# A change to a kernel

A Trainium2 kernel in raw Bass. Each change is traced through the code before it is run; then its result is given, and at the end why.

## The inputs

The reference program's inputs, by name, type and shape:

~~~text
L0_attn_x: float32 [2, 1024, 128]
L0_attn_w_down_q: float32 [64, 128]
L0_attn_w_down_kv: float32 [64, 128]
L0_attn_w_up_q: float32 [1024, 64]
L0_attn_w_up_k: float32 [1024, 64]
L0_attn_w_up_v: float32 [1024, 64]
L0_attn_w_out: float32 [128, 1024]
L0_attn_ln_scale: float32 [128]
L0_attn_ln_bias: float32 [128]
L0_ffn_gate_w: float32 [128, 8]
L0_ffn_gate_b: float32 [8]
L0_ffn_w1: float32 [8, 128, 512]
L0_ffn_b1: float32 [8, 512]
L0_ffn_w2: float32 [8, 512, 128]
L0_ffn_b2: float32 [8, 128]
L0_c: float32 [2, 128]
L0_wmod: float32 [128, 768]
~~~

## The kernel

This version passes the check below. Parts that the changes do not touch are left out, as marked.

~~~python
from contextlib import ExitStack
import numpy as np
import concourse.bass as bass
from concourse import mybir
ALU = mybir.AluOpType
ACT = mybir.ActivationFunctionType
AX = mybir.AxisListType
F32 = mybir.dt.float32
F32R = mybir.dt.float32r
I32 = mybir.dt.int32
P = 128
B, S, D = 2, 1024, 128
# ... lines 13 to 21 left out
E, F = 8, 512
NSL = TB + E - 1
GS = 3
NY = 16
NR = 4
NI = 10
NG = B * NSL // GS
NA = NG // B
FOLD = H // 2 * D + F // P + D
WROW = F + F // P + D
PAD = 4
ROW = D + PAD + D
# ... lines 34 to 36 left out
def ge(eng, sem, value):
    if value > 0:
        eng.wait_ge(sem, value)
def build(nc, t, out):
    ctx = ExitStack()
    with ctx:
# ... lines 43 to 48 left out
        h0_row = sb("h0", [P, NT, ROW])
        h0 = h0_row[:, :, 0:D]
        x_sb = h0_row[:, :, D + PAD:ROW]
# ... lines 52 to 63 left out
        mod = sb("mod", [P, B, 6, D])
# ... lines 65 to 80 left out
        w2_all = big[:, 0:F * E].rearrange("p (e n) -> p e n", e=E)
# ... lines 82 to 101 left out
        xs_row = sb("xs_row", [P, 2, GS, ROW])
# ... lines 103 to 106 left out
        xs_dram = [nc.dram_tensor(f"xs_dram{b}", [NSL * P, ROW], F32, kind="Internal").ap() for b in range(B)]
# ... lines 108 to 120 left out
        ring += [p_flat[:, n * WROW:(n + 1) * WROW] for n in range(NI - 6)]
        w1_sb = [r[:, 0:F] for r in ring]
        b1_sb = [r[:, F:F + F // P] for r in ring]
        b2_sb = [r[:, F + F // P:WROW] for r in ring]
        ys = [c_all[:].rearrange("p t d -> p (t d)")[:, n * D:(n + 1) * D] for n in range(8)]
        ys += [p_flat[:, (NI - 6) * WROW + n * D:(NI - 6) * WROW + (n + 1) * D] for n in range(NY - 8)]
        xT = [moe[:, n, :] for n in range(2)]
        xs = [xs_row[:, n, :, :] for n in range(2)]
        xs += [hT[:, n * GS * ROW:(n + 1) * GS * ROW].rearrange("p (t d) -> p t d", d=ROW) for n in range(2)]
# ... lines 130 to 133 left out
        zero = sb("zero", [P, D + PAD])
        tri = sb("tri", [P, P])
        ones_sq = sb("ones_sq", [P, P])
# ... lines 137 to 153 left out
        signals = {
            "cond_exp": "exp(-c) is there (scalar)",
            "cond_wide": "silu(c) as equal columns (vector)",
            "mod_product": "a part of the modulations is in PSUM (tensor)",
            "mod_copied": "and in SBUF (scalar)",
            "mod_scales": "1 is added to the scales (vector)",
            "gates": "the gates are kept away from zero (vector)",
            "residual": "a batch's x has its gated first block input (gpsimd)",
            "g_product": "half of the folded output weights is in PSUM (tensor)",
            "g_copied": "and in SBUF (scalar)",
            "g_gated": "one batch's, times its gate (gpsimd)",
            "var_ready": "variances of a batch's tokens, before the attention (vector)",
            "dev_ready": "their roots (scalar)",
            "inv_ready": "the inverse roots of batch 1's and its shifts (vector)",
# ... lines 168 to 171 left out
            "tile_norm_1": "the same for batch 1 (scalar)",
            "features_T": "four tiles transposed (tensor)",
            "features": "and scaled and biased in SBUF (scalar)",
            "latent_product": "a part of the latents (tensor)",
            "latent_hi": "its upper bits (scalar)",
            "latent_lo": "its lower bits (batch 0: vector, batch 1: gpsimd)",
            "latent_copied": "batch 1: the whole of it is in SBUF (scalar)",
            "value_product": "a batch's latents with tokens on partitions (tensor)",
            "values": "and in SBUF (scalar)",
# ... lines 181 to 184 left out
            "weights_split": "a step of the split of a pair's up projections (gpsimd)",
            "up_product": "a part of q or k and its swapped twin are in PSUM (tensor)",
            "turned": "a product with cos or sin (vector)",
            "swapped": "its halves of 32 rows changed places, in SBUF (scalar)",
            "rotated": "their sum: a part of the rotated q or k, in PSUM (vector)",
            "upper": "its upper bits (scalar)",
            "lower": "its lower bits; its banks are free (vector)",
            "up_copied": "pair 1: a part and its twin are in SBUF (scalar)",
            "pool_turned": "pair 1: a product with cos or sin (gpsimd)",
            "pool_rotated": "pair 1: their sum (gpsimd)",
            "pool_upper": "pair 1: its upper bits (scalar)",
            "pool_lower": "pair 1: its lower bits (gpsimd)",
            "max_product": "both heads' scores of 128 queries for the maxima (tensor)",
            "max_reduced": "their rows' maxima (vector)",
            "max_row": "both heads' maxima of half the queries, negated (vector)",
            "scores": "both heads' scores of a step, less the maximum (tensor)",
            "probs": "their probabilities (scalar)",
            "sums": "values times a step's probabilities, both heads (tensor)",
            "added": "a step is in the sums of probabilities (gpsimd)",
            "den_product": "a pair's denominators; half of the last pair's (tensor)",
            "den_read": "and read (scalar)",
            "den_columns": "half of the last pair's, queries on partitions (tensor)",
            "inverses": "denominators inverted (vector)",
            "sums_copied": "latent sums of half a pair are in SBUF (scalar)",
            "divided": "and divided (vector)",
            "out_product": "half a pair's share of the output (tensor)",
            "out_added": "and added to x (vector)",
            "var2_ready": "variances of batch 0's sums, then of batch 1's by halves (vector)",
            "inv2_step": "a step of batch 0's inverse roots (gpsimd)",
            "inv2_ready": "the inverse roots, batch 0's with their shifts (gpsimd)",
            "norm2_rows": "batch 0's sums normalised (scalar)",
            "norm2_scaled": "and scaled (gpsimd)",
            "norm2": "second block input: batch 0's (gpsimd), then batch 1's by halves (vector)",
            "norm2_T": "half of it transposed (tensor)",
            "norm2_features": "and in SBUF (scalar)",
            "logit_product": "a batch's logits (tensor)",
            "logits": "biased, less their maximum (vector)",
            "logit_exp": "their exponentials (scalar)",
            "counts": "running counts of the experts' tokens (vector)",
            "counts_before": "summed over partitions (tensor)",
            "weighted": "a batch's tokens times their score (vector)",
            "slots": "first a batch's slots, then its tiles' experts (vector)",
            "slots_T": "a tile of slots transposed (tensor)",
            "slots_in": "and in SBUF (scalar)",
# ... lines 229 to 236 stand in the diff
        c_in, wmod_in, lns_in, down_in, rot_in, vo_in, gatew_in = [
            sem(n) for n in ("c_in", "wmod_in", "lns_in", "down_in", "rot_in", "vo_in", "gatew_in")]
        x_in = [sem(f"x_in{b}") for b in range(B)]
        up_in = sem("up_in")
        row_placed = [sem(f"row_placed{n}") for n in range(2)]
        den_cols_in, inv_out, inv_in = sem("den_cols_in"), sem("inv_out"), sem("inv_in")
        mod_col_in = sem("mod_col_in")
        zeros_out, scattered = sem("zeros_out"), sem("scattered")
        group_in = [sem(f"group_in{n}") for n in range(NR)]
        weights_in = sem("weights_in")
        expert_in = [sem(f"expert_in{n}") for n in range(NI)]
        tile_in = sem("tile_in")
        placed = [sem(f"placed{n}") for n in range(NY)]
        block = ctx.enter_context(nc.Block())
        LAST = NPAIR - 1
        def n_step(p, st):
            return NSTEP * p + st + 1
        def n_add(p, st):
            half, kt = divmod(st, TB)
            return 2 * (TB - 1) * p + (TB - 1) * half + max(kt, 1)
        def wait_adds(eng, p, st):
            eng.wait_ge(s["added"], n_add(p, st))
        def n_part(p, half):
            return 2 * p + half + 1
        def n_den(p, half=0):
            return p + 1 + (half if p == LAST else 0)
        def buf(p, half):
            return 2 if half else p % 2
        def quarter(j):
            return slice(32 * j, 32 * j + 32)
        def n_unit(q, u):
            return 4 * (q == 1) + u + 1 if q < 2 else 4 * (q - 1) + u + 1
        def n_up(q, u):
            return n_unit(q, u) + (4 if q >= 2 else 0)
        def uppers(q, n):
            return (s["pool_upper"], n - 4) if q == 1 else (s["upper"], n)
        def lowers(q):
            return (s["pool_lower"], 4) if q == 1 else (s["lower"], all_units(q))
        def all_units(q):
            return n_unit(q, 3)
        def n_swap(q, u):
            return 4 * (q - 2) + u + 1
        def unit_columns(q, u):
            w, half = UNITS[u]
            return w, slice(half * HALF, (half + 1) * HALF)
        def units_of_max(q, n):
            qt, kh = max_tile(n)
            return n_unit(q, max(UNITS.index((0, qt // 4)), UNITS.index((1, kh))))
        def max_tile(n):
# ... lines 286 to 292 stand in the diff
        V_BANK = [ps_m[:, 0, :], ps_m[:, 0, :]]
        U_BANKS = [(ps_s[:, 0, :], ps_s[:, 1, :]), (ps_s[:, 2, :], ps_s[:, 3, :]), (ps_m[:, 0, :], ps_m[:, 1, :]), (ps_o[:], ps_x[:])]
        def unit_banks(q, u):
            return U_BANKS[u] if q < 2 else (ps_x[:], tmp)
        last_banks = [(ps_m[:, 0, :], ps_x[:]), (ps_x[:], ps_m[:, 1, :])]
        Y_BANK = [ps_s[:, 3, :], ps_o[:], ps_x[:]]
        logit_bank = [ps_x[:], ps_m[:, 0, :]]
        count_bank = [ps_x[:], ps_m[:, 1, :]]
        def max_banks(q, n):
            return ps_s[:, 2 * (n % 2):2 * (n % 2) + 2, :] if q == 0 else ps_m[:]
        @block.tensor
        def _(pe):
            pe.wait_ge(s["cond_wide"], 1)
            pe.wait_ge(wmod_in, 16)
            for b in range(B):
                for n in range(2):
                    nc.tensor.matmul(ps_s[:, 2 * b + n, 0:3 * D], c_rep[:, b, :], wmod_sb[:, n * 3 * D:(n + 1) * 3 * D],
                                     start=True, stop=True).then_inc(s["mod_product"], 1)
            def folded():
                pe.wait_ge(vo_in, 32)
                for n, bank in enumerate((ps_m[:, 1, :], ps_o[:])):
                    for j in range(4):
                        for h in range(2):
                            head = 2 * (4 * n + j) + h
                            ins = nc.tensor.matmul(bank[64 * h:64 * h + 64, j * P:(j + 1) * P], wuv_sb[:, head, :],
                                                   wo_sb[:, head, :], start=True, stop=True)
# ... lines 319 to 358 left out
            def maxima(q, n):
# ... lines 360 to 363 left out
                ge(pe, s["max_reduced"], n - 1 if q == 0 else NMAX * q + n)
# ... lines 365 to 369 left out
            def score(p, st):
# ... lines 371 to 373 left out
                ge(pe, s["probs"], n_step(p, st) - 2)
# ... lines 375 to 393 left out
            def pv(p, st):
                half, kt = divmod(st, TB)
                pe.wait_ge(s["probs"], n_step(p, st))
                if kt == 0:
                    ge(pe, s["sums_copied"], 2 * p + half)
# ... lines 399 to 417 left out
            def den_columns(half):
                pe.wait_ge(s["den_read"], n_den(LAST, half))
                ge(pe, s["out_added"], n_part(LAST, 0) if half else 0)
# ... lines 421 to 435 left out
            def outputs(p, half, bank):
# ... lines 437 to 475 left out
            def h2_features(b, g):
                pe.wait_ge(s["norm2"], g + 2 if b else 1)
                bank = ps_m[:, g, :] if b else ps_x[:]
                if b == 0:
                    pe.wait_ge(*lowers(LAST))
                    ge(pe, s["norm2_features"], g)
# ... lines 482 to 493 left out
            def counts_before(b):
# ... lines 495 to 497 left out
                nc.tensor.matmul(count_bank[b][:, E:2 * E], ones_sq[:], last_tile, start=True, stop=True).then_inc(s["counts_before"], 1)
            for p in range(NPAIR):
                for g in range(NGRP):
# ... lines 501 to 523 left out
                    if p == LAST:
# ... lines 525 to 530 left out
                        if g == 5:
                            outputs(p - 1, 0, ps_s[:, 3, :])
                            outputs(p - 1, 1, ps_x[:])
# ... lines 534 to 536 left out
                    elif p > 0:
# ... lines 538 to 541 left out
                        if g == 4:
                            outputs(p - 1, 0, ps_s[:, 3, :])
                        if g == 6:
                            outputs(p - 1, 1, ps_s[:, 3, :])
            pe.wait_ge(s["probs"], NSTEP * NPAIR)
            den_steps(NSTEP - 2)
            pv(LAST, NSTEP - 2)
            pv(LAST, NSTEP - 1)
            den_columns(1)
            def slots_T(i, k):
                g = k // GS
                if k == NA * GS:
                    pe.wait_ge(tile_in, 16)
                elif k % GS == 0 or k == NA * GS + 1:
                    pe.wait_ge(group_in[g % NR], 16 * (g // NR + 1))
                ge(pe, s["slots_in"], k)
                nc.tensor.transpose(ps_s[:, 2, 0:P], xs[g % NR][:, k % GS, 0:D], ident[:]).then_inc(s["slots_T"], 1)
            expert = {}
            def up_e(i, k):
                if k % (NA * GS) == 0:
                    pe.wait_ge(s["slots"], 2 * (k // (NA * GS)) + 2)
                    pe.wait_ge(weights_in, 16 * E)
                expert[k] = pe.value_load(eid[0:1, k:k + 1], min_val=0, max_val=E - 1)
                pe.wait_ge(s["slots_in"], k + 1)
                pe.wait_ge(expert_in[i], 16 * (k // NI + 1))
                ge(pe, s["hidden"], k - 1)
                for c in range(4):
                    ins = nc.tensor.matmul(ps_s[:, i % 2, c * P:(c + 1) * P], w1_sb[i][:, c * P:(c + 1) * P], xT[i % 2],
                                           start=True, stop=True)
# ... lines 571 to 583 stand in the diff
            for k in range(NG * GS):
                up_e(k % NI, k)
                if k == T_LOG[1]:
                    logits(1, (1,))
                if k + 1 < NG * GS and k + 1 != NA * GS:
                    slots_T((k + 1) % NI, k + 1)
                if k and k != NA * GS:
                    down_e((k - 1) % NI, k - 1)
                if k == NA * GS - 1:
                    down_e(k % NI, k)
                    slots_T((k + 1) % NI, k + 1)
                if k in T_FEAT:
                    h2_features(1, T_FEAT.index(k))
                if k == T_LOG[0]:
                    logits(1, (0,))
                if k == T_CN:
                    counts_before(1)
            down_e((NG * GS - 1) % NI, NG * GS - 1)
        @block.scalar
        def _(act):
            act.wait_ge(c_in, 16)
            nc.scalar.activation(c_e[:, 0, :], c_col[:], ACT.Exp, scale=-1.0).then_inc(s["cond_exp"], 1)
            def root(n):
                act.wait_ge(s["var_ready"], n)
                ts = slice(0, TB) if n <= 2 else slice(TB, NT)
                nc.scalar.activation(sd[:, 1, ts], sd[:, 0, ts], ACT.Sqrt).then_inc(s["dev_ready"], 1)
            root(1)
            for n in range(4):
                act.wait_ge(s["mod_product"], n + 1)
                dst = mod[:, n // 2, 3 * (n % 2):3 * (n % 2) + 3, :].rearrange("p a d -> p (a d)")
                nc.scalar.copy(dst, ps_s[:, n, 0:3 * D]).then_inc(s["mod_copied"], 1)
# ... lines 615 to 623 left out
            def folded_out():
                for n, bank in enumerate((ps_m[:, 1, :], ps_o[:])):
                    act.wait_ge(s["g_product"], n + 1)
                    nc.scalar.copy(g_raw[:, n * HALF:(n + 1) * HALF], bank).then_inc(s["g_copied"], 1)
# ... lines 628 to 633 left out
            def latent_upper(n):
# ... lines 635 to 637 left out
                nc.scalar.copy((cq, ck)[w][:, c:c + HALF], C_BANK[n]).then_inc(s["latent_hi"], 1)
                if n >= 4:
                    nc.scalar.copy(latent_raw[n - 4], C_BANK[n][64:128, :]).then_inc(s["latent_copied"], 1)
            def values_out(b):
                act.wait_ge(s["value_product"], b + 1)
                nc.scalar.copy(c_all[:, TB * b:TB * b + TB, :].rearrange("p a l -> p (a l)"), V_BANK[b]).then_inc(s["values"], 1)
            def upper(q, u):
# ... lines 645 to 648 left out
                nc.scalar.copy(hi_of[w][:, q % 3, c], unit_banks(q, u)[0]).then_inc(s["upper"], 1)
            def swap(q, u):
                act.wait_ge(s["up_product"], n_up(q, u))
                act.wait_ge(s["rotated"], n_unit(q, u) - 1)
                for j in range(4):
                    ins = nc.scalar.copy(tmp[quarter(j), :], ps_x[quarter(j ^ 1), :])
# ... lines 655 to 664 left out
            def o_out(p, half):
                act.wait_ge(s["sums"], NSTEP * p + TB * half + TB)
                ge(act, s["out_product"], n_part(p, half) - (2 if half else 4))
                nc.scalar.copy(ou[:, buf(p, half), :], ps_o[:]).then_inc(s["sums_copied"], 1)
            def den_out(p, bank, half=0):
                act.wait_ge(s["den_product"], n_den(p, half))
                ge(act, den_cols_in, 64 * p)
                ge(act, s["den_columns"], half)
                nc.scalar.copy(den[:], bank).then_inc(s["den_read"], 1)
# ... lines 674 to 677 left out
            def up_copy(u):
                act.wait_ge(s["up_product"], n_unit(1, u))
                straight, swapped = unit_banks(1, u)
                nc.scalar.copy(turn_a[u], straight)
                nc.scalar.copy(turn_b[u], swapped).then_inc(s["up_copied"], 1)
            def upper_1(u):
                w, c = unit_columns(1, u)
                act.wait_ge(s["pool_rotated"], u + 1)
                nc.scalar.copy(hi_of[w][:, 1, c], turn_a[u]).then_inc(s["pool_upper"], 1)
# ... lines 687 to 709 left out
            def h2_rows(tiles):
                act.wait_ge(s["inv2_ready"], 1)
                for k in tiles:
# ... lines 713 to 715 left out
            def h2T_out(b, g):
# ... lines 717 to 721 left out
                else:
                    ins = nc.scalar.copy(to, ps_m[:, g, :] if b else ps_x[:])
# ... lines 724 to 738 left out
                    expo(p, 2 * g + 1)
                    if g % 2 and p + 2 <= LAST:
                        swap(p + 2, g // 2)
                    if g == 0 and p > 0:
                        o_out(p - 1, 1)
                    if g == 4:
                        o_out(p, 0)
                    if p == HP + 2 and g in (3, 4, 5, 6):
                        h2_rows(range(2 * g - 6, 2 * g - 4))
                    if p == LAST - 1 and g in (2, 3):
                        h2T_out(0, g - 2)
                    if p == LAST and g == 0:
                        exp_logits(0)
            den_out(LAST, ps_m[:, 1, :], 1)
            o_out(LAST, 1)
            def hidden(i, k):
                act.wait_ge(s["hidden_product"], k + 1)
                ge(act, s["y_product"], k - 1)
                for c in range(4):
                    ins = nc.scalar.activation(hid[i % 2][:, c * P:(c + 1) * P], ps_s[:, i % 2, c * P:(c + 1) * P], ACT.Relu,
                                               bias=b1_sb[i][:, c:c + 1])
                ins.then_inc(s["hidden"], 1)
            def slots_out(i, k):
                act.wait_ge(s["slots_T"], k + 1)
                ge(act, s["hidden_product"], k - 1)
# ... lines 764 to 770 stand in the diff
                    slots_out((k + 1) % NI, k + 1)
                hidden(k % NI, k)
                if 0 < k <= T_DVE:
                    y_out((k - 1) % NI, k - 1)
                if k in T_FEAT:
                    h2T_out(1, T_FEAT.index(k))
                if k == T_LOG[1]:
                    exp_logits(1)
            for k in range(NA * GS, NG * GS):
                slots_out(k % NI, k)
                if k > NA * GS:
                    hidden((k - 1) % NI, k - 1)
            hidden((NG * GS - 1) % NI, NG * GS - 1)
        @block.gpsimd
        def _(pool):
            V = nc.gpsimd
            V.memset(ident[:], 0.0).then_inc(s["pool_step"], 1)
            pool.wait_ge(s["pool_step"], 1)
            V.affine_select(out=ident[:], in_=ident[:], compare_op=ALU.not_equal, fill=1.0, base=0,
                            pattern=[[-1, P]], channel_multiplier=1).then_inc(s["tables"], 1)
            V.memset(ones_sq[:], 1.0)
            V.memset(half_neg[:], -0.5)
            V.memset(again[:], 1.0).then_inc(s["pool_step"], 1)
            V.memset(zero[:, 0:D], 0.0)
            V.memset(zero[:, D:D + PAD].bitcast(I32), 1 << 20).then_inc(s["pool_step"], 1)
            V.iota(h0_row[:, :, D:D + PAD].bitcast(I32), [[P, NT], [0, PAD]], base=0, channel_multiplier=1)
            pool.wait_ge(s["pool_step"], 3)
            V.memset(again[:].rearrange("p (e t) -> p e t", e=E)[:, :, 0:1], 0.0)
            V.affine_select(out=tri[:], in_=ones_sq[:], compare_op=ALU.is_gt, fill=0.0, base=0,
# ... lines 800 to 804 left out
            def split(q):
# ... lines 806 to 808 left out
                tiles = lambda a: a.rearrange("p w a c -> p (w a) c")
                hi, lo, whole = tiles(wh[:, q % 2, :, :, :]), tiles(wl[:, q % 2, :, :, :]), tiles(wu[:])
                if q >= 2:
                    hi, lo, whole = wh[:, q % 2, :, 0, :], wl[:, q % 2, :, 0, :], wu[:, :, 0, :]
                one = ones_sq[:].unsqueeze(1).to_broadcast([P, 4 if q < 2 else 2, P])
                V.tensor_tensor(hi, whole, one, ALU.mult).then_inc(s["weights_split"], 1)
# ... lines 815 to 818 left out
            def wide(b, m):
                return mod[:, b, m:m + 1, :].to_broadcast([P, TB, D])
            def gated(b):
                pool.wait_ge(s["g_copied"], 2)
                pool.wait_ge(s["value_product"], b + 1)
                V.tensor_tensor(g_all[:, b, :, :], g_raw.rearrange("p (j d) -> p j d", d=D),
                                mod[:, b, 2:3, :].to_broadcast([P, HP, D]), ALU.mult).then_inc(s["g_gated"], 1)
            def residual(b, step):
                tb = slice(b * TB, (b + 1) * TB)
                if step == 0:
                    pool.wait_ge(s["tile_norm_1" if b else "tile_norm"], TB)
                    V.tensor_tensor(h0[:, tb, :], h0[:, tb, :], wide(b, 2), ALU.mult).then_inc(s["residual"], 1)
                else:
                    pool.wait_ge(s["residual"], 2 * b + 1)
                    V.tensor_tensor(x_sb[:, tb, :], x_sb[:, tb, :], h0[:, tb, :], ALU.add).then_inc(s["residual"], 1)
            def modulate(step):
# ... lines 835 to 840 left out
                V.tensor_tensor(hb, hb, wide(1, 1 - step), (ALU.mult, ALU.add)[step]).then_inc(s["modulated"], 1)
# ... lines 842 to 851 left out
            def turn_1(u):
# ... lines 853 to 857 left out
                V.tensor_tensor(a, a, cos_sb[:, c], ALU.mult).then_inc(s["pool_turned"], 1)
                V.tensor_tensor(b, b, sin_sb[:, c], ALU.mult).then_inc(s["pool_turned"], 1)
                pool.wait_ge(s["pool_turned"], 2 * u + 2)
                V.tensor_tensor(a, a, b, ALU.add).then_inc(s["pool_rotated"], 1)
# ... lines 862 to 874 left out
            def add(p, st):
                half, kt = divmod(st, TB)
                pool.wait_ge(s["probs"], n_step(p, st))
                if kt == 1:
                    first = probs[:, (st - 1) % 4, :, :]
                    ge(pool, s["den_product"], n_den(p + half - 2))
                else:
                    first = acc[:, buf(p, half), :, :]
                    pool.wait_ge(s["added"], n_add(p, st) - 1)
                V.tensor_tensor(acc[:, buf(p, half), :, :], first, probs[:, st % 4, :, :], ALU.add).then_inc(s["added"], 1)
            def inverse_root_0():
# ... lines 886 to 892 left out
                V.tensor_tensor(shift[:], mv[:, 0:TB, 0], v, ALU.mult).then_inc(step, 1)
                pool.wait_ge(step, 3)
                V.tensor_tensor(shift[:], zero[:, 0:TB], shift[:], ALU.subtract).then_inc(s["inv2_ready"], 1)
            def modulate_2(step):
# ... lines 897 to 901 left out
                V.tensor_tensor(hb, hb, wide(0, 4 - step), (ALU.mult, ALU.add)[step]).then_inc(s[("norm2_scaled", "norm2")[step]], 1)
# ... lines 903 to 905 left out
                V.tensor_tensor(v, v, half_neg[:, 0:4], ALU.pow).then_inc(s["inv2_ready"], 1)
            def scatter(b):
                pool.wait_ge(zeros_out, 16 * 2 * B)
                pool.wait_ge(s["slots"], 2 * b + 1)
                for k in range(b * TB, (b + 1) * TB):
                    pool.wait_ge(s["weighted"], k + 1)
                    nc.gpsimd.indirect_dma_start(out=xs_dram[b], out_offset=bass.IndirectOffsetOnAxis(ap=slot[:, k:k + 1], axis=0),
                                                 in_=h0_row[:, k, :], in_offset=None).then_inc(scattered, 16)
            for p in range(LAST):
                for st in range(NSTEP):
                    if st % TB:
                        add(p, st)
                    if st == 0 and p == HP + 2:
                        inverse_root_0()
                    if st == 0 and p in (HP + 3, HP + 4):
                        modulate_2(p - HP - 3)
                    if st == TB and p + 3 <= LAST:
                        split(p + 3)
                    if st == 0 and 1 <= p <= 4:
                        pool.wait_ge(s["added"], n_add(p - 1, NSTEP - 1))
                        latent_lower(p + 3)
                        pool.wait_ge(s["latent_lo"], p + 4)
                    if st == 0 and p < 4:
                        residual(p // 2, p % 2)
                    if st == 0 and p == 4:
# ... lines 931 to 946 stand in the diff
            seq = [0]
            V = nc.vector
            def then(ins):
                seq[0] += 1
                ins.then_inc(s["vector_step"], 1)
                dve.wait_ge(s["vector_step"], seq[0])
            V.memset(ones[:], 1.0)
            V.memset(one_row[:].bitcast(F32), 0.0)
            then(V.memset(neg_row[:].bitcast(F32), 0.0))
            V.memset(one_row[0:1, :].bitcast(F32), 1.0)
            V.memset(one_row[64:65, :].bitcast(F32), 1.0).then_inc(s["constants"], 1)
            then(V.memset(head_row[:], 0.0))
            for n in range(4):
                V.memset(head_row[32 * n:32 * n + 1, n // 2:n // 2 + 1], 1.0)
            def statistics(src, tiles):
                for k in tiles:
                    ins = V.bn_stats(bst[:, k, :], src[:, k, :])
                then(ins)
                for k in tiles:
                    ins = V.bn_aggr(mv[:, k, :], bst[:, k, :])
                then(ins)
                ts = slice(tiles[0], tiles[-1] + 1)
                V.tensor_scalar_add(sd[:, 0, ts], mv[:, ts, 1], EPS).then_inc(s["var_ready"], 1)
            def inverse(tiles, n):
                ts = slice(tiles[0], tiles[-1] + 1)
                dve.wait_ge(s["dev_ready"], n)
                then(V.reciprocal(sd[:, 0, ts], sd[:, 1, ts]))
                if n >= 3:
                    V.scalar_tensor_tensor(out=shift[:], in0=mv[:, ts, 0], scalar=-1.0, in1=sd[:, 0, ts],
                                           op0=ALU.mult, op1=ALU.mult).then_inc(s["inv_ready"], 1)
            def normalise(dst, src, tiles):
                for k in tiles:
                    ins = V.tensor_scalar(dst[:, k, :], src[:, k, :], mv[:, k, 0:1], sd[:, 0, k:k + 1],
                                          ALU.subtract, ALU.mult)
# ... lines 981 to 988 left out
            then(V.tensor_tensor(c_e[:, 0, :], c_e[:, 2, :], c_col[:], ALU.mult))
# ... lines 990 to 1000 left out
            then(V.scalar_tensor_tensor(out=hb, in0=mod_now(1), scalar=1.0, in1=hb, op0=ALU.add, op1=ALU.mult))
            then(V.tensor_tensor(hb, hb, mod_now(0), ALU.add))
# ... lines 1003 to 1013 left out
            def turn(q, u):
# ... lines 1015 to 1018 left out
                V.tensor_tensor(straight, straight, cos_sb[:, c], ALU.mult).then_inc(s["turned"], 1)
                part = tmp[:, 0:c.stop - c.start]
                ge(dve, s["rotated"], n - 1)
                V.tensor_tensor(part, swapped, sin_sb[:, c], ALU.mult).then_inc(s["turned"], 1)
                dve.wait_ge(s["turned"], 2 * n)
                V.tensor_tensor(straight, straight, part, ALU.add).then_inc(s["rotated"], 1)
            def turn_cos(q, u):
                straight, swapped = unit_banks(q, u)
                dve.wait_ge(s["swapped"], n_swap(q, u))
                V.tensor_tensor(straight, straight, cos_sb[:, unit_columns(q, u)[1]], ALU.mult).then_inc(s["turned"], 1)
            def turn_sin(q, u):
                straight, swapped = unit_banks(q, u)
                V.tensor_tensor(swapped, swapped, sin_sb[:, unit_columns(q, u)[1]], ALU.mult).then_inc(s["turned"], 1)
            def turn_sum(q, u):
# ... lines 1033 to 1035 left out
                V.tensor_tensor(straight, straight, swapped, ALU.add).then_inc(s["rotated"], 1)
# ... lines 1037 to 1041 left out
            def reduce_max(q, n):
                qt, kh = max_tile(n)
                dve.wait_ge(s["max_product"], NMAX * q + n + 1)
                ge(dve, s["max_row"], 2 * q + n // TB - 1)
                V.reduce_max(mx[:, :, kh, qt], max_banks(q, n), AX.X).then_inc(s["max_reduced"], 1)
            def neg_max(q, half):
                dve.wait_ge(s["max_reduced"], NMAX * q + TB * (half + 1))
                ge(dve, row_placed[half], 128 * q)
# ... lines 1050 to 1055 left out
            V.tensor_scalar_add(mod[:, :, 1:5:3, :], mod[:, :, 1:5:3, :], 1.0).then_inc(s["mod_scales"], 1)
            gates = mod[:, :, 2:6:3, :]
            then(V.tensor_scalar(g_tmp, gates, 0.0, 2.0, ALU.is_ge, ALU.mult))
            then(V.tensor_scalar(g_abs, gates, -1.0, 0.25, ALU.mult, ALU.max))
            then(V.tensor_tensor(gates, gates, g_abs, ALU.max))
            V.scalar_tensor_tensor(out=gates, in0=g_tmp, scalar=-1.0, in1=gates,
                                   op0=ALU.add, op1=ALU.mult).then_inc(s["gates"], 1)
# ... lines 1063 to 1082 left out
            def divide(p, half):
# ... lines 1084 to 1086 left out
                V.tensor_tensor(o, o, rr[:, half, :], ALU.mult).then_inc(s["divided"], 1)
            def out_add(p, half, bank):
# ... lines 1089 to 1093 left out
                V.tensor_tensor(xt, xt, bank.rearrange("p (t d) -> p t d", d=D), ALU.add).then_inc(s["out_added"], 1)
# ... lines 1095 to 1097 left out
            def out_add_last(half):
                dve.wait_ge(s["out_product"], n_part(LAST, half))
                dve.wait_ge(s["inverses"], n_den(LAST, half))
                for h in range(2):
                    for n in range(4):
                        xt = x_sb[:, TB + 4 * half + n, :]
                        ins = V.scalar_tensor_tensor(out=xt, in0=last_banks[half][h][:, n * P:(n + 1) * P],
                                                     scalar=rc_col[:, half, 2 * n + h:2 * n + h + 1], in1=xt,
                                                     op0=ALU.mult, op1=ALU.add)
# ... lines 1107 to 1110 left out
            def block_stats(tiles):
                for k in tiles:
                    ins = V.bn_stats(bst[:, k, :], x_sb[:, k, :])
                then(ins)
            def block_norm(tiles):
                for k in tiles:
                    ins = V.bn_aggr(mv[:, k, :], bst[:, k, :])
                if tiles[0] < TB:
# ... lines 1119 to 1121 left out
                ts = slice(tiles[0], tiles[-1] + 1)
                V.tensor_scalar_add(sd[:, 0, ts], mv[:, ts, 1], EPS).then_inc(s["var2_ready"], 1)
            def block_out(half):
                tiles = T1[4 * half:4 * half + 4]
                ts = slice(tiles[0], tiles[-1] + 1)
                wide = lambda m: mod[:, 1, m:m + 1, :].to_broadcast([P, 4, D])
                dve.wait_ge(s["inv2_ready"], half + 2)
                for k in tiles:
                    ins = V.tensor_scalar(h2[:, k, :], x_sb[:, k, :], mv[:, k, 0:1], sd[:, 0, k:k + 1],
                                          ALU.subtract, ALU.mult)
# ... lines 1132 to 1136 left out
                then(V.tensor_tensor(h2[:, ts, :], h2[:, ts, :], wide(4), ALU.mult))
                V.tensor_tensor(h2[:, ts, :], h2[:, ts, :], wide(3), ALU.add).then_inc(s["norm2"], 1)
                dve.wait_ge(s["norm2"], 2)
            def block_rows():
                dve.wait_ge(s["norm2_T"], 4)
                ts = slice(T1[4], T1[7] + 1)
                wide = lambda m: mod[:, 1, m:m + 1, :].to_broadcast([P, 4, D])
                then(V.tensor_tensor(h2[:, ts, :], h2[:, ts, :], wide(4), ALU.mult))
                then(V.tensor_tensor(h2[:, ts, :], h2[:, ts, :], wide(3), ALU.add))
# ... lines 1146 to 1149 left out
            def judge(b):
# ... lines 1151 to 1155 left out
                then(V.tensor_tensor(r[2], by_tok(logit_bank[b][:, 0:TB * E]), row(gb_sb[:]), ALU.add))
                then(V.reduce_max(rs[:, 0, :], r[2], AX.X))
                V.tensor_tensor(r[0], r[2], tok(rs[:, 0, :]), ALU.subtract).then_inc(s["logits"], 1)
            def choose(b):
                r = [by_tok(rt[b][:, n, :]) for n in range(8)]
                dve.wait_ge(s["logits"], b + 1)
                then(V.scalar_tensor_tensor(out=r[4], in0=r[0], scalar=0.0, in1=row(rev[:]), op0=ALU.is_equal, op1=ALU.mult))
# ... lines 1163 to 1166 left out
                then(V.scalar_tensor_tensor(out=r[6], in0=r[5], scalar=-2.0, in1=r[1], op0=ALU.mult, op1=ALU.add))
# ... lines 1168 to 1170 left out
                V.tensor_tensor(rs[:, 7, :], rs[:, 5, :], rs[:, 2, :], ALU.mult)
                then(V.tensor_tensor(r[7], r[7], row(rev[:]), ALU.mult))
                V.tensor_scalar(rs[:, 8, :], rs[:, 7, :], 0.0, 100.0, ALU.is_le, ALU.mult)
                then(V.reduce_max(rs[:, 6, :], r[7], AX.X))
                then(V.tensor_tensor(rs[:, 9, :], rs[:, 6, :], rs[:, 8, :], ALU.add))
# ... lines 1176 to 1179 left out
                V.tensor_tensor_scan(count, again[:], one_hot, 0.0, ALU.mult, ALU.add).then_inc(s["counts"], 1)
                V.tensor_tensor(rs[:, 3, :], rs[:, 9, :], rs[:, 4, :], ALU.is_lt)
                then(V.tensor_tensor(rs[:, 5, :], rs[:, 9, :], rs[:, 4, :], ALU.is_ge))
                V.tensor_tensor(rs[:, 7, :], rs[:, 7, :], rs[:, 3, :], ALU.mult)
                then(V.tensor_tensor(rs[:, 5, :], rs[:, 2, :], rs[:, 5, :], ALU.mult))
                then(V.tensor_tensor(rs[:, 10, :], rs[:, 7, :], rs[:, 5, :], ALU.add))
                dve.wait_ge(s["counts"], b + 1)
            def scaled(b):
                for k in range(b * TB, (b + 1) * TB):
                    V.tensor_scalar(xw[:, k, :], h2[:, k, :], rs[:, 10, k - b * TB:k - b * TB + 1], None,
                                    ALU.mult).then_inc(s["weighted"], 1)
            def find_slots(b):
# ... lines 1192 to 1197 left out
                then(V.tensor_tensor_scan(cn[:, 3, :], ones_sq[:, 0:E], cn[:, 2, :], 0.0, ALU.mult, ALU.add))
                then(V.tensor_tensor(cn[:, 4, :], cn[:, 3, :], cn[:, 2, :], ALU.subtract))
                then(V.scalar_tensor_tensor(out=cn[:, 5, :], in0=cn[:, 4, :], scalar=float(P), in1=before,
                                            op0=ALU.mult, op1=ALU.add))
                then(V.tensor_tensor(by_exp(at), by_exp(count), cn[:, 5, :].unsqueeze(2).to_broadcast([P, E, TB]), ALU.add))
                then(V.tensor_tensor(at, at, one_hot, ALU.mult))
# ... lines 1204 to 1240 left out
                        if g in (2, 4):
                            block_stats(T0[2 * g - 4:2 * g])
                        if g == 6:
                            block_norm(T0)
            p = LAST
            judge(0)
            choose(0)
            recip(p - 1)
            find_slots(0)
            divide(p - 1, 0)
            divide(p - 1, 1)
            out_add(p - 1, 0, ps_s[:, 3, :])
            out_add(p - 1, 1, ps_x[:])
            recip_last(0)
            for half in range(2):
                out_add_last(half)
                block_stats(T1[4 * half:4 * half + 4])
                block_norm(T1[4 * half:4 * half + 4])
                block_out(half)
                if half == 0:
                    recip_last(1)
            def y_out(i, k):
                dve.wait_ge(s["y_product"], k + 1)
                ge(dve, placed[k % NY], 16 * (k // NY))
                y = ys[k % NY]
# ... lines 1266 to 1272 stand in the diff
            def token_ids(g):
                if g == NA:
                    dve.wait_ge(tile_in, 16)
                dve.wait_ge(group_in[g % NR], 16 * (g // NR + 1))
# ... lines 1277 to 1292 stand in the diff
                y_out(k % NI, k)
            for k in range(NA * GS, NG * GS):
                if k % GS == 0:
                    token_ids(k // GS)
                if k > NA * GS:
                    y_out((k - 1) % NI, k - 1)
            y_out((NG * GS - 1) % NI, NG * GS - 1)
        @block.sync
        def _(sp):
            def weights(q):
                ge(sp, s["weights_split"], 2 * q)
                sp.dma_start(wu[:], t["wqk"][q % HP]).then_inc(up_in, 16)
            def max_rows(q, half):
                sp.wait_ge(s["max_row"], 2 * q + half + 1)
                if q >= 2:
                    sp.wait_ge(s["scores"], n_step(q - 2, TB * half + TB - 1))
                for h in range(2):
                    for n in range(4):
                        row = neg_row[64 * h:64 * h + 1, q % 2, half * HALF + n * P:half * HALF + (n + 1) * P]
                        sp.dma_start(row.bitcast(F32), nm[:, half, h, n:n + 1].bitcast(F32)).then_inc(row_placed[half], 16)
            def den_cols(p, halves):
                sp.wait_ge(s["den_read"], n_den(p))
                ge(sp, s["inverses"], p)
                for half in halves:
                    for h in range(2):
                        j = 32 * (2 * half + h)
# ... lines 1319 to 1330 left out
            def expert_weights(e0, e1):
                for e in range(e0, e1):
                    sp.dma_start(w2_all[:, e, :], t["expert_w2"][e]).then_inc(weights_in, 16)
            def tokens(g):
# ... lines 1335 to 1337 left out
            tokens(0)
            tokens(1)
# ... lines 1340 to 1343 left out
            tokens(2)
            tokens(3)
# ... lines 1346 to 1353 left out
            for b in range(B):
                sp.dma_start(xs_dram[b][:, 0:D + PAD].rearrange("(t p) d -> p t d", p=P),
                             zero[:].unsqueeze(1).to_broadcast([P, NSL, D + PAD])).then_inc(zeros_out, 16)
                sp.dma_start(xs_dram[b][:, D + PAD:ROW].rearrange("(t p) d -> p t d", p=P),
                             zero[:, 0:D].unsqueeze(1).to_broadcast([P, NSL, D])).then_inc(zeros_out, 16)
            weights(2)
            sp.wait_ge(s["constants"], 1)
            max_rows(0, 0)
            max_rows(0, 1)
            weights(3)
            for p in range(NPAIR):
                if p > 0:
                    max_rows(p, 1)
                    if p == LAST:
                        sp.wait_ge(s["rotated"], all_units(LAST))
                        sp.wait_ge(s["weights_split"], 2 * NPAIR)
                        sp.wait_ge(s["g_gated"], B)
                        expert_weights(0, E)
                    den_cols(p - 1, (0, 1))
                    inv_rows(p - 1, (0, 1))
                    inv_spread(p - 1, (0, 1))
                if p < LAST:
                    max_rows(p + 1, 0)
                if p + 4 <= LAST:
                    weights(p + 4)
                if p == 1:
                    sp.wait_ge(s["mod_scales"], 1)
                    for n in range(2):
                        sp.dma_start(mod_col[:, n:n + 1], mod[0:1, 1, 3 + n, :]).then_inc(mod_col_in, 16)
# ... lines 1383 to 1396 stand in the diff
                    sp.dma_start(xs[g % NR][:, 0:1, :], rows[:, 0:1, :]).then_inc(tile_in, 16)
                    sp.dma_start(xs[g % NR][:, 1:GS, :], rows[:, 1:GS, :]).then_inc(group_in[g % NR], 16)
                else:
                    sp.dma_start(xs[g % NR], rows).then_inc(group_in[g % NR], 16)
            sp.wait_ge(s["divided"], n_part(LAST - 1, 1))
            sp.wait_ge(s["slots"], 2)
            for g in range(NG):
                if g == NA:
                    sp.wait_ge(s["slots"], 4)
                if g != NA:
                    slots_in(g)
                for k in range(GS * g, GS * g + GS):
                    expert_data(k)
                if g == NA:
                    slots_in(g)
            for n in range(NY):
                sp.wait_ge(placed[n], 16 * ((NG * GS - 1 - n) // NY + 1))
def tables():
    inv_freq = 1.0 / 10000.0 ** (np.arange(0, DH, 2, dtype=np.float32) / DH)
    freqs = np.outer(np.arange(S, dtype=np.float32), inv_freq)
    cos = np.concatenate([np.cos(freqs), np.cos(freqs)], -1)[:, ::2].T
    sin = np.concatenate([np.sin(freqs), np.sin(freqs)], -1)[:, ::2].T
    return (np.ascontiguousarray(np.concatenate([cos] * 4), dtype=np.float32),
            np.ascontiguousarray(np.concatenate([-sin, sin] * 2), dtype=np.float32))
def layout(i):
# ... lines 1422 to 1444 left out
def kernel(**inputs):
    import concourse.bacc as bacc
    from concourse.bass_utils import run_bass_kernel_spmd
# ... lines 1448 to 1455 left out
~~~

## The check

Each version is built for the chip and then run in the instruction-level simulator with its race detector on. The run must end, and the outputs must be finite and agree with the reference within bounds. A version can fail by a data race, a semaphore race, a deadlock, NaN or inf, wrong values, a read of memory that it has not written, or a refusal by the build. The simulator fills memory that was never written with NaN and refuses most reads of bytes that still belong to an earlier tile.

## Change 1, to the kernel above

~~~diff
--- before.py
+++ after.py
@@ -229,8 +229,12 @@
             "hidden_product": "a tile's hidden layer (tensor)",
             "hidden": "with bias and relu (scalar)",
             "y_product": "a tile's outputs (tensor)",
-            "y_copied": "and in SBUF (scalar, from tile T_DVE on vector with b2)",
-            "finished": "times the gate, plus the tokens' x (vector)",
+            "y_copied": "and in SBUF with b2, from tile T_DVE on (vector)",
+            "finished": "times the gate, plus the tokens' x, from tile T_DVE on (vector)",
+            "early_copied": "the first T_DVE tiles' outputs are in SBUF (scalar)",
+            "early_bias": "the first T_DVE tiles' outputs have b2 (gpsimd)",
+            "early_gate": "and their gate (gpsimd)",
+            "early_finished": "and the tokens' x (gpsimd)",
             "token_ids": "the tokens of a group's slots (vector)",
         }
         s = {n: sem("s_" + n) for n in signals}
@@ -286,7 +290,13 @@
             return 4 * (n // TB) + n % TB // 2, n % 2
         def rows(h):
             return slice(64 * h, 64 * h + 64)
-        T_FEAT, T_LOG, T_CN, T_SCAT, T_DVE = (0, 2), (1, 3), 5, 3, 6
+        def wait_finished(eng, n):
+            ge(eng, s["early_finished"], min(n, T_DVE))
+            ge(eng, s["finished"], n - T_DVE)
+        def wait_copied(eng, n):
+            ge(eng, s["early_copied"], min(n, T_DVE))
+            ge(eng, s["y_copied"], n - T_DVE)
+        T_FEAT, T_LOG, T_CN, T_SCAT, T_DVE = (0, 2), (1, 3), 5, 5, 5
         T_BANK = [ps_s[:, 0, :], ps_s[:, 1, :], ps_m[:, 0, :], ps_m[:, 1, :]]
         C_BANK = [ps_s[:, 2, :], ps_s[:, 3, :], ps_s[:, 0, :], ps_s[:, 1, :],
                   ps_m[:, 0, :], ps_m[:, 1, :], ps_o[:], ps_x[:]]
@@ -571,13 +581,11 @@
                 ins.then_inc(s["hidden_product"], 1)
             def down_e(i, k):
                 pe.wait_ge(s["hidden"], k + 1)
-                ge(pe, s["y_copied"], k - 2)
+                wait_copied(pe, k - 2)
                 y = Y_BANK[k % 3][:, 0:D]
                 for c in range(4):
                     ins = nc.tensor.matmul(y, hid[i % 2][:, c * P:(c + 1) * P],
-                                           w2_all[:, expert[k], c * P:(c + 1) * P], start=(c == 0), stop=(c == 3 and k >= T_DVE))
-                if k < T_DVE:
-                    ins = nc.tensor.matmul(y, ones_sq[0:1, :], b2_sb[i][0:1, :], start=False, stop=True)
+                                           w2_all[:, expert[k], c * P:(c + 1) * P], start=(c == 0), stop=(c == 3))
                 ins.then_inc(s["y_product"], 1)
             slots_T(0, 0)
             last_outputs(1)
@@ -764,7 +772,7 @@
                 nc.scalar.copy(xT[i % 2], ps_s[:, 2, 0:P]).then_inc(s["slots_in"], 1)
             def y_out(i, k):
                 act.wait_ge(s["y_product"], k + 1)
-                nc.scalar.copy(ys[k % NY], Y_BANK[k % 3][:, 0:D]).then_inc(s["y_copied"], 1)
+                nc.scalar.copy(ys[k % NY], Y_BANK[k % 3][:, 0:D]).then_inc(s["early_copied"], 1)
             slots_out(0, 0)
             for k in range(NA * GS):
                 if k + 1 < NA * GS:
@@ -931,16 +939,26 @@
                         gated(1)
             def place(k):
                 pool.wait_ge(s["token_ids"], k // GS + 1)
-                pool.wait_ge(s["finished"], k + 1)
+                wait_finished(pool, k + 1)
                 nc.gpsimd.indirect_dma_start(out=out, out_offset=bass.IndirectOffsetOnAxis(ap=token[:, k:k + 1], axis=0),
                                              in_=ys[k % NY], in_offset=None, bounds_check=NT * P - 1,
                                              oob_is_err=False).then_inc(placed[k % NY], 16)
+            def early_finish(k):
+                y = ys[k % NY]
+                pool.wait_ge(s["early_copied"], k + 1)
+                V.tensor_tensor(y, y, b2_sb[k % NI], ALU.add).then_inc(s["early_bias"], 1)
+                pool.wait_ge(s["early_bias"], k + 1)
+                V.tensor_tensor(y, y, mod[:, 0, 5, :], ALU.mult).then_inc(s["early_gate"], 1)
+                pool.wait_ge(s["early_gate"], k + 1)
+                V.tensor_tensor(y, y, xs[k // GS % NR][:, k % GS, D + PAD:ROW], ALU.add).then_inc(s["early_finished"], 1)
             scatter(0)
             inverse_root(0)
             inverse_root(1)
             for k in range(NG * GS):
                 if k == T_SCAT:
                     scatter(1)
+                if k < T_DVE:
+                    early_finish(k)
                 place(k)
         @block.vector
         def _(dve):
@@ -1266,7 +1284,7 @@
                 V.tensor_tensor(y, Y_BANK[k % 3][:, 0:D], b2_sb[i], ALU.add).then_inc(s["y_copied"], 1)
                 finish(k)
             def finish(k):
-                dve.wait_ge(s["y_copied"], k + 1)
+                dve.wait_ge(s["y_copied"], k - T_DVE + 1)
                 y = ys[k % NY]
                 then(V.tensor_tensor(y, y, mod[:, k // (NA * GS), 5, :], ALU.mult))
                 V.tensor_tensor(y, y, xs[k // GS % NR][:, k % GS, D + PAD:ROW], ALU.add).then_inc(s["finished"], 1)
@@ -1277,16 +1295,10 @@
                 V.tensor_copy(token[:, GS * g:GS * g + GS], xs[g % NR][:, :, D].bitcast(I32)).then_inc(s["token_ids"], 1)
             token_ids(0)
             token_ids(1)
-            finish(0)
-            finish(1)
             block_rows()
             judge(1)
             choose(1)
-            finish(2)
             find_slots(1)
-            finish(3)
-            finish(4)
-            finish(5)
             for k in range(T_DVE, NA * GS):
                 if k % GS == 0:
                     token_ids(k // GS)
@@ -1383,14 +1395,16 @@
             def expert_data(k):
                 if 6 <= k < NI:
                     sp.wait_ge(s["out_product"], n_part(LAST, 1))
-                ge(sp, s["y_copied"], k - NI + 1)
+                if NI <= k < NI + T_DVE:
+                    sp.wait_ge(s["early_bias"], k - NI + 1)
+                wait_copied(sp, k - NI + 1)
                 e = sp.value_load(eid[0:1, k:k + 1], min_val=0, max_val=E - 1)
                 sp.dma_start(ring[k % NI], t["experts"][e]).then_inc(expert_in[k % NI], 16)
             def slots_in(g):
                 b, n = divmod(g, NA)
                 if g in (2, 3):
                     sp.wait_ge(s["out_product"], n_part(LAST, 1))
-                ge(sp, s["finished"], GS * (g - 3))
+                wait_finished(sp, GS * (g - 3))
                 sp.wait_ge(scattered, 16 * TB * (b + 1))
                 rows = xs_dram[b][n * (GS * P):(n + 1) * (GS * P), :].rearrange("(t p) d -> p t d", p=P)
                 if g == NA:
~~~

### Trace

1. Diff hunk by hunk.
 - Signals: adds `early_copied`, `early_bias`, `early_gate`, `early_finished`; rewords `y_copied` and `finished`.
 - Helpers: `wait_finished` and `wait_copied` split a count n at `T_DVE`. `T_SCAT` goes from 3 to 5, `T_DVE` from 6 to 5.
 - tensor `down_e`: waits through `wait_copied(pe, k - 2)`; the b2 matmul on early tiles goes; stop is at c == 3 for every tile. It writes `Y_BANK[k % 3]`.
 - scalar `y_out`: increments `early_copied`.
 - gpsimd: `place` uses `wait_finished`; new `early_finish(k)` for k < 5, on `ys`, `b2_sb`, `mod`, `xs`; `scatter(1)` comes at k = 5.
 - vector: `finish` waits for `y_copied` k - 4; six `finish` calls go.
 - sync: `expert_data` and `slots_in` waits are rewritten.

2. Sizes. TB = S/P = 8, NSL = 8 + 8 - 1 = 15, NG = 2·15/3 = 10, NA = 5, so 30 tiles, 15 per batch. NY = 16, NI = 10, NR = 4.

3. Does each tile get exactly one evacuation? Scalar: `if 0 < k <= T_DVE: y_out(..., k - 1)` runs k = 1..5, so tiles 0..4. Vector: `range(T_DVE, NA * GS)` gives 5..14, and the second loop with its tail gives 15..29. Together they make 30, no overlap. `early_copied` ends at 5 and `y_copied` at 25.

4. `down_e` reuses the bank of tile k-3.
 - k = 3: `wait_copied(1)` is `early_copied >= 1`, tile 0.
 - k = 7: n = 5, `early_copied >= 5`, tile 4; the y part is 0 and skipped.
 - k = 8: n = 6, `early_copied >= 5` and `y_copied >= 1`, tile 5.
 - k = 29: n = 27, `y_copied >= 22`, tile 26 (26 - 5 + 1 = 22).
 Each count names the right reader. The group of four matmuls opens with start at c = 0 and closes at c = 3.

5. Is `early_finish` legal on its engine? Its operands are `ys` in `c_all`, `b2_sb`, `mod` and `xs`, all SBUF; the Trainium skill's GPSIMD page bars only PSUM, and `Y_BANK` is read by scalar. Each view is [P, D] = [128, 128], fp32. The b2 view is the one that vector's `y_out` adds over all partitions, so the rows hold it on all 128, not only the row 0 that the removed matmul read.

6. Are its three in-place steps ordered? That skill page warns that consecutive Pool instructions are not a barrier between cores. `pool.wait_ge(s["early_bias"], k + 1)` stands before the gate multiply, and `early_gate` before the last add. `place` waits for `early_finished` k+1 before its DMA reads `ys`. All closed.

7. Who writes its inputs?
 - `ys[k]`: scalar copy, `early_copied >= k + 1`.
 - `b2_sb[k]`: the expert DMA. `up_e` waits `expert_in[i]`; `down_e(k)` follows, increments `y_product`, which scalar waits on before `early_copied`. The chain reaches gpsimd.
 - `xs` groups 0 and 1: the tensor queue's `slots_T` waits `group_in` at k = 0 and k = 3, upstream of the same chain.
 - `mod[:, 0, 5, :]`: `gates = mod[:, :, 2:6:3, :]` covers 2 and 5 in one instruction. Gpsimd's `residual(0, 0)` and `gated` read index 2, and that ordering also orders index 5; the exact wait is in left-out lines.

8. Can the ring slot be overwritten while gpsimd adds b2? Expert k = 10 overwrites slot 0: `if NI <= k < NI + T_DVE` waits `early_bias >= 1`. k = 14 waits for 5. k = 15 overwrites slot 5, tile 5's: `wait_copied(6)` gives `y_copied >= 1`, which is vector's b2 add itself. k = 29: n = 20, `y_copied >= 15`, tile 19. Right throughout.

9. The `xs` slot has two readers now, vector's `token_ids` and gpsimd's add. `slots_in(4)` waits `early_finished >= 3`, which no longer comes from vector. Could the DMA overwrite slot 0 before `token_ids(0)` has read it? Gpsimd issues `early_finish(0)`, `place(0)`, `early_finish(1)` and so on, and `place(0)` starts with `pool.wait_ge(s["token_ids"], 1)`. The third `early_finished` follows that wait, so the read is ordered. `slots_in(5)`: n = 6, `early_finished >= 5` and `finished >= 1`; tile 5's `finished` comes after `token_ids(1)` on vector, and `place(3)` waits for 2 too. g = 9: n = 18, `finished >= 13`, tile 17, right.

10. Vector's removed `finish(0)`, `finish(1)` took waits with them (`y_copied` 1 and 2). `block_rows` keeps `norm2_T >= 4`, covering the transposes that read h2. The logits of batch 1 need features copied by scalar at k = 2, after `y_out(1)`. `find_slots` runs after `choose`; its own waits are left out. No printed access leaned on the removed waits. Token columns are written by the two `token_ids` before, then at k = 6, 9, 12. Tile 5 uses group 1, already written.

11. Deadlock, with the later scatter. Gpsimd must pass places 0..4 before `scatter(1)`. Tile 4: scalar at k = 5 needs `down_e(4)`, in the tensor iteration 5, after `up_e(5)` and `slots_T(6)`; these need group 2 and expert 5, neither of which waits for batch 1's scatter. Scalar's `exp_logits(1)` at k = 3 needs vector's `judge(1)`, which now follows `block_rows` directly. Tensor's logits at k = 3 need `up_e(3)`, not an unreached tile. `counts_before(1)` at tensor k = 5 frees `find_slots(1)`, then `y_out(5)`.
 Sync at k = 10..14 waits only for `early_bias` 1..5; at k = 15..17 for `y_copied` 1..3. `slots_in(5)` waits `scattered` 256, from gpsimd k = 5, which needs slots and `weighted` of vector only. Tensor's first batch-1 `slots_T` comes after `down_e(14)`. Nothing circular.

12. Later `ys` reuse: `y_out(16)` waits `placed[0] >= 16`, from `place(0)`; 16..20 cover the early slots.

13. Each new semaphore has one incrementing engine, and `y_copied` and `finished` now have only vector, so `finish(5)` waits for 1 and gets its own add. Four more semaphores: about 80 signals plus 50 others, under the 256 on the core, of which some are reserved.

14. Weighing. The riskiest new access is gpsimd's late read of `b2_sb` and `xs` after the PSUM bank has been freed; `early_bias` before experts 10..14 and `wait_finished` in `slots_in`, with `place`'s token wait between early tiles, close it. What remains is a left-out use of the old counts. The forecast is a pass.

Verdict before the run: it passes the check (chance of passing: 86 in 100).

### Result

The version passed the check. It also gave the right result on a Trainium2 chip.

## Why change 1 passed

A near version failed with a semaphore race:

~~~text
SemaphoreRace: DVE (I-11442) increments semaphore 177:s_y_copied from 5 to 6 and is not ordered after Pool (I-9392)'s wait for it >= 5, which can be met by Activation (I-8292) (incremented it to 5) and also by this update: on hardware the wait may pass after either.
~~~

From that version to this one (the hunks that bear on the fault; one other is left out):

~~~diff
--- before.py
+++ after.py
@@ -293,4 +294,7 @@
             ge(eng, s["early_finished"], min(n, T_DVE))
             ge(eng, s["finished"], n - T_DVE)
+        def wait_copied(eng, n):
+            ge(eng, s["early_copied"], min(n, T_DVE))
+            ge(eng, s["y_copied"], n - T_DVE)
         T_FEAT, T_LOG, T_CN, T_SCAT, T_DVE = (0, 2), (1, 3), 5, 5, 5
         T_BANK = [ps_s[:, 0, :], ps_s[:, 1, :], ps_m[:, 0, :], ps_m[:, 1, :]]
@@ -578,5 +582,5 @@
             def down_e(i, k):
                 pe.wait_ge(s["hidden"], k + 1)
-                ge(pe, s["y_copied"], k - 2)
+                wait_copied(pe, k - 2)
                 y = Y_BANK[k % 3][:, 0:D]
                 for c in range(4):
@@ -769,5 +773,5 @@
             def y_out(i, k):
                 act.wait_ge(s["y_product"], k + 1)
-                nc.scalar.copy(ys[k % NY], Y_BANK[k % 3][:, 0:D]).then_inc(s["y_copied"], 1)
+                nc.scalar.copy(ys[k % NY], Y_BANK[k % 3][:, 0:D]).then_inc(s["early_copied"], 1)
             slots_out(0, 0)
             for k in range(NA * GS):
@@ -942,5 +946,5 @@
             def early_finish(k):
                 y = ys[k % NY]
-                pool.wait_ge(s["y_copied"], k + 1)
+                pool.wait_ge(s["early_copied"], k + 1)
                 V.tensor_tensor(y, y, b2_sb[k % NI], ALU.add).then_inc(s["early_bias"], 1)
                 pool.wait_ge(s["early_bias"], k + 1)
@@ -1281,5 +1285,5 @@
                 finish(k)
             def finish(k):
-                dve.wait_ge(s["y_copied"], k + 1)
+                dve.wait_ge(s["y_copied"], k - T_DVE + 1)
                 y = ys[k % NY]
                 then(V.tensor_tensor(y, y, mod[:, k // (NA * GS), 5, :], ALU.mult))
@@ -1394,5 +1398,5 @@
                 if NI <= k < NI + T_DVE:
                     sp.wait_ge(s["early_bias"], k - NI + 1)
-                ge(sp, s["y_copied"], k - NI + 1)
+                wait_copied(sp, k - NI + 1)
                 e = sp.value_load(eid[0:1, k:k + 1], min_val=0, max_val=E - 1)
                 sp.dma_start(ring[k % NI], t["experts"][e]).then_inc(expert_in[k % NI], 16)
~~~

Most fragile was the tile count. The scalar engine evacuates tiles 0 to 4, vector tiles 5 to 29, and nothing orders vector's first copy after scalar's last. `y_out` of tile 5 waits only for `y_product` 6 (its `placed` wait is zero and skipped); `down_e` of tile 5 had waited for copy 3 and for `hidden` 6, which scalar issues before its copy of tile 4.

The near version let both engines increment `y_copied`. Pool's `early_finish(4)` waited for 5, a value scalar's fifth copy or vector's update could supply. The message names this pair: Activation raised it to 5, DVE from 5 to 6, unordered after Pool's wait. With tile 4 uncopied, Pool could add b2 to stale `ys[4]`; that corruption on a chip is not run.

Here scalar raises `early_copied`, vector alone raises `y_copied`, and `pool.wait_ge(s["early_copied"], k + 1)` counts scalar's copies only. `wait_copied` splits the tensor and sync waits likewise.

The kernel before also shared `y_copied`. There vector's `finish(5)`, waiting for 6, preceded vector's first increment; change 1 removes it. The deciding rule fits the message: an increment that a wait does not count, and that can stand in for one that it counts, must be ordered after that wait or after the increments that it counts.

The trace in hindsight. Step 13 decided it: `y_copied` and `finished` "now have only vector". Steps 3, 4 and 8 recount correctly. False in step 9: "two readers now"; tensor's `slots_T` also reads `xs`, making three. False in step 11: "needs slots and `weighted` of vector only"; `scatter` also waits for `zeros_out` 64, already met by `scatter(0)`. Also false there: sync at k = 10..14 "waits only for `early_bias` 1..5"; `wait_copied` adds `early_copied` 1 to 5, which `early_bias` implies, and `slots_in(4)`, before k = 12, waits for `early_finished` 3. Step 10 names `finish(0)` and `finish(1)` with waits 1 and 2; the six removed calls waited for 1 to 6, and the last ordered vector's increments after scalar's. Step 2's TB, step 7's ordering of `mod` and step 10's `find_slots` waits rest on left-out lines; step 13's signal total is an estimate. The pass leaves no simulator failure there; the chip result was also right.

To carry over. When evacuation of a tile stream is split between two engines and a block of waits is removed, check for each count whether the second engine's increment can stand in for the first engine's last one; here a semaphore per engine, with every wait split at the boundary, closes it.
